# State-space stage reworked: 64-row layout for the scan, tanh gate, two image buffers, and a transposing contraction

A Trainium2 kernel in Tile, reviewed for correctness before it was run.

## The reference

~~~python
import numpy as np
import jax
import jax.numpy as jnp
def _softmax(x, axis=-1):
    return jax.nn.softmax(x, axis=axis)
def _gelu(x):
    return jax.nn.gelu(x, approximate=True)
def _silu(x):
    return jax.nn.silu(x)
def _sigmoid(x):
    return jax.nn.sigmoid(x)
def _layernorm(x, axis=-1, eps=1e-5):
    m = jnp.mean(x, axis=axis, keepdims=True)
    v = jnp.var(x, axis=axis, keepdims=True)
    return (x - m) / jnp.sqrt(v + eps)
def _scatter_add(tgt, idx, src, axis=0):
    return tgt.at[idx].add(src)
def _segment_sum(src, seg, n):
    return jax.ops.segment_sum(src, seg, n)
kernel_name = 'mk_metaformer_d2_conv_nhwc96_ecd697'
def setup_inputs(seed: int = 0):
    np.random.seed(seed)
    _w = jnp.asarray
    def _rec_inputs():
        import jax
        import jax.numpy as jnp
        _gk = jax.random.key(seed)
        x = 7.572e-06 + 1 * jax.random.normal(jax.random.fold_in(_gk, 1), (32, 56, 56, 96), jnp.float32)
        return x
    x = _rec_inputs()
    def _L0_conv_setup():
        import jax, jax.numpy as jnp
        import numpy as np
        WS = 7
        HEADS = 3
        HD = 32
        HIDDEN = 96
        DISP = WS // 2
        NEG_INF = float('-inf')
        def _relative_indices():
            idx = np.array([[i, j] for i in range(WS) for j in range(WS)])
            rel = idx[None, :, :] - idx[:, None, :] + WS - 1
            return rel.astype(np.int32)
        def _upper_lower_mask():
            m = np.zeros((WS * WS, WS * WS), dtype=np.float32)
            m[-DISP * WS:, :-DISP * WS] = NEG_INF
            m[:-DISP * WS, -DISP * WS:] = NEG_INF
            return m
        key = jax.random.key(seed)
        ks = jax.random.split(key, 6)
        B, H, W = (32, 56, 56)
        inner = HEADS * HD
        return {'x': jax.random.normal(ks[0], (B, H, W, HIDDEN), jnp.float32), 'w_qkv': jax.random.normal(ks[1], (HIDDEN, inner * 3), jnp.float32) * 0.05, 'b_qkv': jax.random.normal(ks[2], (inner * 3,), jnp.float32) * 0.05, 'pos_embedding': jax.random.normal(ks[3], (2 * WS - 1, 2 * WS - 1), jnp.float32), 'w_out': jax.random.normal(ks[4], (inner, HIDDEN), jnp.float32) * 0.05, 'b_out': jax.random.normal(ks[5], (HIDDEN,), jnp.float32) * 0.05}
    _L0_conv_all = _L0_conv_setup()
    _L0_conv_in = {k: v for k, v in _L0_conv_all.items() if k in ('w_qkv', 'b_qkv', 'pos_embedding', 'w_out', 'b_out', )}
    del _L0_conv_all
    def _L0_ffn_setup():
        import jax, jax.numpy as jnp
        import numpy as np
        def _float_quantize(x, exp_bits, man_bits):
            bias = 2 ** (exp_bits - 1) - 1
            _, e = jnp.frexp(x)
            e = e - 1
            e = jnp.maximum(e, 1 - bias)
            scale = jnp.exp2((e - man_bits).astype(x.dtype))
            q = jnp.round(x / scale) * scale
            max_val = jnp.asarray((2.0 - 2.0 ** (-man_bits)) * 2.0 ** bias, x.dtype)
            q = jnp.where(jnp.abs(q) > max_val, jnp.sign(q) * jnp.inf, q)
            return jnp.where(x == 0, jnp.zeros_like(x), q)
        EXP_MUL, MAN_MUL = (5, 2)
        EXP_ACC, MAN_ACC = (5, 10)
        q_mul = lambda x: _float_quantize(x, EXP_MUL, MAN_MUL)
        q_acc = lambda x: _float_quantize(x, EXP_ACC, MAN_ACC)
        def _qlinear(x, W, b):
            y = q_acc(jnp.einsum('bsk,nk->bsn', q_mul(x), q_mul(W)))
            return q_acc(y + q_mul(b))
        key = jax.random.key(seed)
        ks = jax.random.split(key, 5)
        n_embd, hidden = (96, 4 * 96)
        B, S = (16, 4096)
        s_in = 1.0 / np.sqrt(n_embd)
        s_h = 1.0 / np.sqrt(hidden)
        return {'x': jax.random.normal(ks[0], (B, S, n_embd), jnp.float32), 'W1': jax.random.normal(ks[1], (hidden, n_embd), jnp.float32) * s_in, 'b1': jax.random.normal(ks[2], (hidden,), jnp.float32) * s_in, 'W2': jax.random.normal(ks[3], (n_embd, hidden), jnp.float32) * s_h, 'b2': jax.random.normal(ks[4], (n_embd,), jnp.float32) * s_h}
    _L0_ffn_all = _L0_ffn_setup()
    _L0_ffn_in = {k: v for k, v in _L0_ffn_all.items() if k in ('W1', 'b1', 'W2', 'b2', )}
    del _L0_ffn_all
    def _L1_conv_setup():
        import jax, jax.numpy as jnp
        import numpy as np
        CH = 96
        E = 2 * CH
        S = 16
        LN_EPS = 0.001
        def _layernorm(x, gamma, beta):
            mean = jnp.mean(x, axis=-1, keepdims=True)
            var = jnp.mean(jnp.square(x - mean), axis=-1, keepdims=True)
            return (x - mean) / jnp.sqrt(var + LN_EPS) * gamma + beta
        def _ssm_scan(u, A, B, C, D):
            Bn, H, W, Ech = u.shape
            u_t = jnp.moveaxis(u, 2, 0)
            def step(state, u_w):
                st = state * A + u_w[..., None] * B
                y = jnp.sum(st * C, axis=-1) + S * u_w * D
                return (st, y)
            init = jnp.zeros((Bn, H, Ech, S), dtype=u.dtype)
            _, y = jax.lax.scan(step, init, u_t)
            return jnp.moveaxis(y, 0, 2)
        key = jax.random.key(seed)
        ks = jax.random.split(key, 8)
        inputs = jax.random.normal(ks[0], (8, 128, 128, CH), dtype=jnp.float32)
        scale = 0.05
        return {'inputs': inputs, 'ln_gamma': jnp.ones((CH,), jnp.float32), 'ln_beta': jnp.zeros((CH,), jnp.float32), 'W_expand': jax.random.normal(ks[1], (CH, E), jnp.float32) * scale, 'W_gate': jax.random.normal(ks[2], (CH, E), jnp.float32) * scale, 'A': jax.random.normal(ks[3], (E, S), jnp.float32) * scale, 'B': jax.random.normal(ks[4], (E, S), jnp.float32) * scale, 'C': jax.random.normal(ks[5], (E, S), jnp.float32) * scale, 'D': jnp.zeros((E,), jnp.float32), 'W_out': jax.random.normal(ks[6], (E, CH), jnp.float32) * scale}
    _L1_conv_all = _L1_conv_setup()
    _L1_conv_in = {k: v for k, v in _L1_conv_all.items() if k in ('ln_gamma', 'ln_beta', 'W_expand', 'W_gate', 'A', 'B', 'C', 'D', 'W_out', )}
    del _L1_conv_all
    def _L1_ffn_setup():
        import jax, jax.numpy as jnp
        import numpy as np
        def _float_quantize(x, exp_bits, man_bits):
            bias = 2 ** (exp_bits - 1) - 1
            _, e = jnp.frexp(x)
            e = e - 1
            e = jnp.maximum(e, 1 - bias)
            scale = jnp.exp2((e - man_bits).astype(x.dtype))
            q = jnp.round(x / scale) * scale
            max_val = jnp.asarray((2.0 - 2.0 ** (-man_bits)) * 2.0 ** bias, x.dtype)
            q = jnp.where(jnp.abs(q) > max_val, jnp.sign(q) * jnp.inf, q)
            return jnp.where(x == 0, jnp.zeros_like(x), q)
        EXP_MUL, MAN_MUL = (5, 2)
        EXP_ACC, MAN_ACC = (5, 10)
        q_mul = lambda x: _float_quantize(x, EXP_MUL, MAN_MUL)
        q_acc = lambda x: _float_quantize(x, EXP_ACC, MAN_ACC)
        def _qlinear(x, W, b):
            y = q_acc(jnp.einsum('bsk,nk->bsn', q_mul(x), q_mul(W)))
            return q_acc(y + q_mul(b))
        key = jax.random.key(seed)
        ks = jax.random.split(key, 5)
        n_embd, hidden = (96, 4 * 96)
        B, S = (16, 4096)
        s_in = 1.0 / np.sqrt(n_embd)
        s_h = 1.0 / np.sqrt(hidden)
        return {'x': jax.random.normal(ks[0], (B, S, n_embd), jnp.float32), 'W1': jax.random.normal(ks[1], (hidden, n_embd), jnp.float32) * s_in, 'b1': jax.random.normal(ks[2], (hidden,), jnp.float32) * s_in, 'W2': jax.random.normal(ks[3], (n_embd, hidden), jnp.float32) * s_h, 'b2': jax.random.normal(ks[4], (n_embd,), jnp.float32) * s_h}
    _L1_ffn_all = _L1_ffn_setup()
    _L1_ffn_in = {k: v for k, v in _L1_ffn_all.items() if k in ('W1', 'b1', 'W2', 'b2', )}
    del _L1_ffn_all
    return {
        "x": x,
        "L0_conv_w_qkv": _L0_conv_in["w_qkv"],
        "L0_conv_b_qkv": _L0_conv_in["b_qkv"],
        "L0_conv_pos_embedding": _L0_conv_in["pos_embedding"],
        "L0_conv_w_out": _L0_conv_in["w_out"],
        "L0_conv_b_out": _L0_conv_in["b_out"],
        "L0_ffn_W1": _L0_ffn_in["W1"],
        "L0_ffn_b1": _L0_ffn_in["b1"],
        "L0_ffn_W2": _L0_ffn_in["W2"],
        "L0_ffn_b2": _L0_ffn_in["b2"],
        "L1_conv_ln_gamma": _L1_conv_in["ln_gamma"],
        "L1_conv_ln_beta": _L1_conv_in["ln_beta"],
        "L1_conv_W_expand": _L1_conv_in["W_expand"],
        "L1_conv_W_gate": _L1_conv_in["W_gate"],
        "L1_conv_A": _L1_conv_in["A"],
        "L1_conv_B": _L1_conv_in["B"],
        "L1_conv_C": _L1_conv_in["C"],
        "L1_conv_D": _L1_conv_in["D"],
        "L1_conv_W_out": _L1_conv_in["W_out"],
        "L1_ffn_W1": _L1_ffn_in["W1"],
        "L1_ffn_b1": _L1_ffn_in["b1"],
        "L1_ffn_W2": _L1_ffn_in["W2"],
        "L1_ffn_b2": _L1_ffn_in["b2"],
    }
def reference(x, L0_conv_w_qkv, L0_conv_b_qkv, L0_conv_pos_embedding, L0_conv_w_out, L0_conv_b_out, L0_ffn_W1, L0_ffn_b1, L0_ffn_W2, L0_ffn_b2, L1_conv_ln_gamma, L1_conv_ln_beta, L1_conv_W_expand, L1_conv_W_gate, L1_conv_A, L1_conv_B, L1_conv_C, L1_conv_D, L1_conv_W_out, L1_ffn_W1, L1_ffn_b1, L1_ffn_W2, L1_ffn_b2):
    import jax
    import jax.numpy as jnp
    def _L0_conv_ref(x, w_qkv, b_qkv, pos_embedding, w_out, b_out):
        import jax, jax.numpy as jnp
        import numpy as np
        WS = 7
        HEADS = 3
        HD = 32
        HIDDEN = 96
        DISP = WS // 2
        NEG_INF = float('-inf')
        def _relative_indices():
            idx = np.array([[i, j] for i in range(WS) for j in range(WS)])
            rel = idx[None, :, :] - idx[:, None, :] + WS - 1
            return rel.astype(np.int32)
        def _upper_lower_mask():
            m = np.zeros((WS * WS, WS * WS), dtype=np.float32)
            m[-DISP * WS:, :-DISP * WS] = NEG_INF
            m[:-DISP * WS, -DISP * WS:] = NEG_INF
            return m
        B, H, W, _ = x.shape
        nw_h, nw_w = (H // WS, W // WS)
        nw = nw_h * nw_w
        scale = HIDDEN ** (-0.5)
        rel = jnp.asarray(_relative_indices())
        ul_mask = jnp.asarray(_upper_lower_mask())
        xs = jnp.roll(x, (-DISP, -DISP), axis=(1, 2))
        qkv = xs @ w_qkv + b_qkv
        q, k, v = jnp.split(qkv, 3, axis=-1)
        def to_windows(e):
            e = e.reshape(B, nw_h, WS, nw_w, WS, HEADS, HD)
            e = e.transpose(0, 5, 1, 3, 2, 4, 6)
            return e.reshape(B, HEADS, nw, WS * WS, HD)
        q, k, v = (to_windows(q), to_windows(k), to_windows(v))
        att = jnp.einsum('bhwid,bhwjd->bhwij', q, k) * scale
        att = att + pos_embedding[rel[:, :, 0], rel[:, :, 1]]
        att = att.at[:, :, -nw_w:].add(ul_mask)
        att = jax.nn.softmax(att, axis=-1)
        out = jnp.einsum('bhwij,bhwjd->bhwid', att, v)
        out = out.reshape(B, HEADS, nw_h, nw_w, WS, WS, HD)
        out = out.transpose(0, 2, 4, 3, 5, 1, 6).reshape(B, H, W, HEADS * HD)
        out = out @ w_out + b_out
        out = jnp.roll(out, (DISP, DISP), axis=(1, 2))
        return out
    def _L0_ffn_ref(x, W1, b1, W2, b2):
        import jax, jax.numpy as jnp
        import numpy as np
        def _float_quantize(x, exp_bits, man_bits):
            bias = 2 ** (exp_bits - 1) - 1
            _, e = jnp.frexp(x)
            e = e - 1
            e = jnp.maximum(e, 1 - bias)
            scale = jnp.exp2((e - man_bits).astype(x.dtype))
            q = jnp.round(x / scale) * scale
            max_val = jnp.asarray((2.0 - 2.0 ** (-man_bits)) * 2.0 ** bias, x.dtype)
            q = jnp.where(jnp.abs(q) > max_val, jnp.sign(q) * jnp.inf, q)
            return jnp.where(x == 0, jnp.zeros_like(x), q)
        EXP_MUL, MAN_MUL = (5, 2)
        EXP_ACC, MAN_ACC = (5, 10)
        q_mul = lambda x: _float_quantize(x, EXP_MUL, MAN_MUL)
        q_acc = lambda x: _float_quantize(x, EXP_ACC, MAN_ACC)
        def _qlinear(x, W, b):
            y = q_acc(jnp.einsum('bsk,nk->bsn', q_mul(x), q_mul(W)))
            return q_acc(y + q_mul(b))
        h = jax.nn.relu(_qlinear(x, W1, b1))
        y = _qlinear(h, W2, b2)
        return y
    def _L1_conv_ref(inputs, ln_gamma, ln_beta, W_expand, W_gate, A, B, C, D, W_out):
        import jax, jax.numpy as jnp
        import numpy as np
        CH = 96
        E = 2 * CH
        S = 16
        LN_EPS = 0.001
        def _layernorm(x, gamma, beta):
            mean = jnp.mean(x, axis=-1, keepdims=True)
            var = jnp.mean(jnp.square(x - mean), axis=-1, keepdims=True)
            return (x - mean) / jnp.sqrt(var + LN_EPS) * gamma + beta
        def _ssm_scan(u, A, B, C, D):
            Bn, H, W, Ech = u.shape
            u_t = jnp.moveaxis(u, 2, 0)
            def step(state, u_w):
                st = state * A + u_w[..., None] * B
                y = jnp.sum(st * C, axis=-1) + S * u_w * D
                return (st, y)
            init = jnp.zeros((Bn, H, Ech, S), dtype=u.dtype)
            _, y = jax.lax.scan(step, init, u_t)
            return jnp.moveaxis(y, 0, 2)
        x = _layernorm(inputs, ln_gamma, ln_beta)
        x_proj = jnp.einsum('bhwc,ce->bhwe', x, W_expand)
        gate = jax.nn.sigmoid(jnp.einsum('bhwc,ce->bhwe', x, W_gate))
        ssm_out = _ssm_scan(x_proj, A, B, C, D)
        gated = gate * ssm_out
        return jnp.einsum('bhwe,ec->bhwc', gated, W_out)
    def _L1_ffn_ref(x, W1, b1, W2, b2):
        import jax, jax.numpy as jnp
        import numpy as np
        def _float_quantize(x, exp_bits, man_bits):
            bias = 2 ** (exp_bits - 1) - 1
            _, e = jnp.frexp(x)
            e = e - 1
            e = jnp.maximum(e, 1 - bias)
            scale = jnp.exp2((e - man_bits).astype(x.dtype))
            q = jnp.round(x / scale) * scale
            max_val = jnp.asarray((2.0 - 2.0 ** (-man_bits)) * 2.0 ** bias, x.dtype)
            q = jnp.where(jnp.abs(q) > max_val, jnp.sign(q) * jnp.inf, q)
            return jnp.where(x == 0, jnp.zeros_like(x), q)
        EXP_MUL, MAN_MUL = (5, 2)
        EXP_ACC, MAN_ACC = (5, 10)
        q_mul = lambda x: _float_quantize(x, EXP_MUL, MAN_MUL)
        q_acc = lambda x: _float_quantize(x, EXP_ACC, MAN_ACC)
        def _qlinear(x, W, b):
            y = q_acc(jnp.einsum('bsk,nk->bsn', q_mul(x), q_mul(W)))
            return q_acc(y + q_mul(b))
        h = jax.nn.relu(_qlinear(x, W1, b1))
        y = _qlinear(h, W2, b2)
        return y
    def _gn(v, G=32, eps=1e-5):
        B_, H_, W_, C_ = v.shape
        g = v.reshape(B_, H_, W_, G, C_ // G)
        m = jnp.mean(g, axis=(1, 2, 4), keepdims=True)
        s = jnp.var(g, axis=(1, 2, 4), keepdims=True)
        return ((g - m) / jnp.sqrt(s + eps)).reshape(v.shape)
    def _ln_c(v, eps=1e-6):
        m = jnp.mean(v, axis=-1, keepdims=True)
        s = jnp.var(v, axis=-1, keepdims=True)
        return (v - m) / jnp.sqrt(s + eps)
    def _ln_t(v, eps=1e-5):
        m = jnp.mean(v, axis=-1, keepdims=True)
        s = jnp.var(v, axis=-1, keepdims=True)
        return (v - m) / jnp.sqrt(s + eps)
    def _to_tokens(v):
        B_, H_, W_, C_ = v.shape
        return v.reshape(B_, H_ * W_, C_)
    def _from_tokens(t, like):
        return t.reshape(like.shape)
    x = x + _L0_conv_ref(_ln_c(x), L0_conv_w_qkv, L0_conv_b_qkv, L0_conv_pos_embedding, L0_conv_w_out, L0_conv_b_out)
    t = _to_tokens(x)
    t = t + _L0_ffn_ref(_ln_t(t), L0_ffn_W1, L0_ffn_b1, L0_ffn_W2, L0_ffn_b2)
    x = _from_tokens(t, x)
    x = x + _L1_conv_ref(_ln_c(x), L1_conv_ln_gamma, L1_conv_ln_beta, L1_conv_W_expand, L1_conv_W_gate, L1_conv_A, L1_conv_B, L1_conv_C, L1_conv_D, L1_conv_W_out)
    t = _to_tokens(x)
    t = t + _L1_ffn_ref(_ln_t(t), L1_ffn_W1, L1_ffn_b1, L1_ffn_W2, L1_ffn_b2)
    x = _from_tokens(t, x)
    return x
~~~

## The kernel before

This version passed the check below.

~~~python
from contextlib import ExitStack
import concourse.bass as bass
import concourse.tile as tile
from concourse import mybir
from concourse.masks import make_identity
from concourse._compat import with_exitstack
F32 = mybir.dt.float32
F16 = mybir.dt.float16
F8 = mybir.dt.float8e5
AF = mybir.ActivationFunctionType
ALU = mybir.AluOpType
AX = mybir.AxisListType
C = 96
HW = 56
WS = 7
SH = 3
NH = 3
HD = 32
HID = 4 * C
E = 2 * C
NS = 16
TP = 2 * HW
G = 7
NBLK = 4
NRP = NBLK * G
NTOK = G * TP
NWB = 16
NPAIR = NWB // 2
W2 = WS * WS
OVER = 64 - W2
HALF = NPAIR * W2
PADW = HW + SH
SPLITS = ((0, 4), (4, 7))
MASKED = -1.0e30
LNC_EPS = 1e-6
LNT_EPS = 1e-5
SSM_EPS = 1e-3
@with_exitstack
def kernel_body(
    ctx: ExitStack,
    tc: tile.TileContext,
    x: bass.AP,
    w_qkv: bass.AP,
    b_qkv: bass.AP,
    pos: bass.AP,
    w_out: bass.AP,
    b_out: bass.AP,
    f0_w1: bass.AP,
    f0_b1: bass.AP,
    f0_w2: bass.AP,
    f0_b2: bass.AP,
    gamma: bass.AP,
    beta: bass.AP,
    w_expand: bass.AP,
    w_gate: bass.AP,
    ssm_a: bass.AP,
    ssm_b: bass.AP,
    ssm_c: bass.AP,
    ssm_d: bass.AP,
    ssm_w_out: bass.AP,
    f1_w1: bass.AP,
    f1_b1: bass.AP,
    f1_w2: bass.AP,
    f1_b2: bass.AP,
    out: bass.AP,
):
    nc = tc.nc
    nimg = x.shape[0]
    nblocks = nimg * NBLK
    const = ctx.enter_context(tc.tile_pool(name="const", bufs=1))
    xpool = ctx.enter_context(tc.tile_pool(name="xpool", bufs=6))
    work = ctx.enter_context(tc.tile_pool(name="work", bufs=1))
    two = ctx.enter_context(tc.tile_pool(name="two", bufs=2))
    three = ctx.enter_context(tc.tile_pool(name="three", bufs=3))
    psum = ctx.enter_context(tc.tile_pool(name="psum", bufs=8, space=bass.MemoryType.PSUM))
    dram = ctx.enter_context(tc.tile_pool(name="dram", bufs=1, space=bass.MemoryType.DRAM))
    def bank(name):
        return psum.tile([128, 512], F32, tag="ps", name=name)
    def block_dmas(img, blk):
        def rows(t, h, n):
            return t[img, h : h + 2 * n].rearrange("(g r) w c -> (r w) g c", r=2)
        def row(t, h):
            return t[img, h]
        h0 = 2 * G * blk + SH
        if h0 + 2 * G <= HW:
            return [(slice(0, TP), slice(0, G), lambda t: rows(t, h0, G))]
        n = (HW - h0) // 2
        wrapped = (h0 + 2 * n + 2) % HW
        return [
            (slice(0, TP), slice(0, n), lambda t: rows(t, h0, n)),
            (slice(0, HW), n, lambda t: row(t, HW - 1)),
            (slice(HW, TP), n, lambda t: row(t, 0)),
            (slice(0, TP), slice(n + 1, G), lambda t: rows(t, wrapped, G - n - 1)),
        ]
    xtiles = {}
    def load(i):
        if i >= nblocks:
            return
        xb = xpool.tile([TP, G, C], F32, tag="xb", name=f"xb_{i}")
        for parts, pairs, src in block_dmas(i // NBLK, i % NBLK):
            nc.sync.dma_start(xb[parts, pairs, :], src(x))
        xtiles[i] = xb
    def store(i):
        xb = xtiles.pop(i)
        for parts, pairs, dst in block_dmas(i // NBLK, i % NBLK):
            nc.sync.dma_start(dst(out), xb[parts, pairs, :])
    load(0)
    ident = const.tile([128, 128], F32, name="ident")
    make_identity(nc, ident)
    neg_half = const.tile([TP, G], F32, name="neg_half")
    nc.gpsimd.memset(neg_half, -0.5)
    wqkv = const.tile([C + 1, 3 * C], F32, name="wqkv")
    nc.scalar.dma_start(wqkv[0:C, :], w_qkv)
    nc.scalar.dma_start(wqkv[C : C + 1, :], b_qkv[None, :])
    wo = const.tile([C + 1, C], F32, name="wo")
    nc.scalar.dma_start(wo[0:C, :], w_out)
    nc.scalar.dma_start(wo[C : C + 1, :], b_out[None, :])
    ffns = []
    for n, (w1, b1, w2, b2) in enumerate(((f0_w1, f0_b1, f0_w2, f0_b2), (f1_w1, f1_b1, f1_w2, f1_b2))):
        w1s = three.tile([128, 3, C], F32, tag="tmp", name=f"w1s_{n}")
        nc.scalar.dma_start(w1s, w1.rearrange("(h p) c -> p h c", p=128))
        pt = bank(f"w1t_{n}")
        for h in range(3):
            nc.tensor.transpose(pt[0:C, h * 128 : (h + 1) * 128], w1s[:, h, :], ident)
        w1q = const.tile([C, HID], F8, name=f"w1q_{n}")
        nc.vector.tensor_copy(w1q, pt[0:C, 0:HID], saturate=False)
        w2s = three.tile([C, HID], F32, tag="tmp", name=f"w2s_{n}")
        nc.scalar.dma_start(w2s, w2)
        pt = bank(f"w2t_{n}")
        for h in range(3):
            nc.tensor.transpose(pt[:, h * C : (h + 1) * C], w2s[:, h * 128 : (h + 1) * 128], ident[0:C, 0:C])
        w2q = const.tile([128, 3, C], F8, name=f"w2q_{n}")
        nc.vector.tensor_copy(w2q, pt[:, 0 : 3 * C].rearrange("p (h c) -> p h c", h=3), saturate=False)
        b1s = const.tile([128, 3], F32, name=f"b1s_{n}")
        nc.scalar.dma_start(b1s, b1.rearrange("(h p) -> p h", p=128))
        b1e = const.tile([128, 3], F8, name=f"b1e_{n}")
        nc.vector.tensor_copy(b1e, b1s, saturate=False)
        b1q = const.tile([128, 3], F32, name=f"b1q_{n}")
        nc.vector.tensor_copy(b1q, b1e)
        b2s = three.tile([TP, C], F32, tag="tmp", name=f"b2s_{n}")
        nc.scalar.dma_start(b2s, b2[None, :].to_broadcast([TP, C]))
        b2e = const.tile([TP, C], F8, name=f"b2e_{n}")
        nc.vector.tensor_copy(b2e, b2s, saturate=False)
        b2q = const.tile([TP, C], F16, name=f"b2q_{n}")
        nc.vector.tensor_copy(b2q, b2e)
        ffns.append((w1q, b1q, w2q, b2q))
    gam = const.tile([C, 1], F32, name="gam")
    nc.scalar.dma_start(gam, gamma[:, None])
    bet = const.tile([C, 1], F32, name="bet")
    nc.scalar.dma_start(bet, beta[:, None])
    weg = const.tile([C, 2 * E], F32, name="weg")
    nc.scalar.dma_start(weg[:, 0:E], w_expand)
    nc.scalar.dma_start(weg[:, E : 2 * E], w_gate)
    wso = const.tile([C, 2, C], F32, name="wso")
    nc.scalar.dma_start(wso, ssm_w_out.rearrange("(h p) c -> p h c", p=C))
    bias1 = const.tile([128, W2], F32, name="bias1")
    nc.vector.memset(bias1, 0.0)
    for iy in range(WS):
        for ix in range(WS):
            for par in range(2):
                p = par * 64 + iy * WS + ix
                eng = nc.scalar if par else nc.sync
                eng.dma_start(
                    bias1[p : p + 1, :].rearrange("p (a b) -> p a b", a=WS),
                    pos[None, WS - 1 - iy : 2 * WS - 1 - iy, WS - 1 - ix : 2 * WS - 1 - ix],
                )
    bias = const.tile([128, NPAIR, W2], F32, name="bias")
    nc.vector.tensor_copy(bias, bias1[:, None, :].to_broadcast([128, NPAIR, W2]))
    cut = (WS - SH) * WS
    mask = const.tile([128, W2], F32, name="mask")
    nc.vector.memset(mask, 0.0)
    nc.vector.memset(mask[:, cut:W2], MASKED)
    low = const.tile([128, W2], F32, name="low")
    nc.vector.memset(low, 0.0)
    nc.vector.memset(low[:, 0:cut], MASKED)
    for par in range(2):
        half = mask[par * 64 : par * 64 + 64, :]
        nc.gpsimd.affine_select(
            out=half, in_=half, pattern=[[0, W2]], compare_op=ALU.is_ge, fill=0.0, base=cut - 1, channel_multiplier=-1
        )
        half = low[par * 64 : par * 64 + 64, :]
        nc.gpsimd.affine_select(
            out=half, in_=half, pattern=[[0, W2]], compare_op=ALU.is_ge, fill=0.0, base=-cut, channel_multiplier=1
        )
    nc.vector.tensor_add(mask, mask, low)
    bias_last = const.tile([128, NPAIR, W2], F32, name="bias_last")
    nc.vector.tensor_copy(bias_last, bias)
    nc.vector.tensor_tensor(
        bias_last[:, NPAIR // 2 :, :],
        bias[:, NPAIR // 2 :, :],
        mask[:, None, :].to_broadcast([128, NPAIR // 2, W2]),
        ALU.add,
    )
    abc = three.tile([C, 3, 2, NS], F32, tag="tmp", name="ssm_abc")
    for n, src in enumerate((ssm_a, ssm_b, ssm_c)):
        nc.scalar.dma_start(abc[:, n], src.rearrange("(h p) s -> p h s", p=C))
    a_t, b_t, c_t = abc[:, 0], abc[:, 1], abc[:, 2]
    d_t = const.tile([C, 2], F32, name="ssm_d")
    nc.scalar.dma_start(d_t, ssm_d.rearrange("(h p) -> p h", p=C))
    powers = work.tile([C, 2, HW, NS], F32, tag="u", name="powers")
    nc.gpsimd.tensor_copy(powers[:, :, 0, :], b_t)
    for t in range(1, HW):
        nc.gpsimd.tensor_tensor(powers[:, :, t, :], powers[:, :, t - 1, :], a_t, ALU.mult)
    nc.gpsimd.tensor_tensor(powers, powers, c_t[:, :, None, :].to_broadcast([C, 2, HW, NS]), ALU.mult)
    taps = three.tile([C, 2, 2 * HW], F32, tag="tmp", name="taps")
    nc.vector.memset(taps, 0.0)
    nc.vector.tensor_reduce(taps[:, :, HW:], powers, op=ALU.add, axis=AX.X)
    nc.vector.scalar_tensor_tensor(taps[:, :, HW], d_t, float(NS), taps[:, :, HW], op0=ALU.mult, op1=ALU.add)
    taps_d = dram.tile([E, 2 * HW], F32, name="taps_d")
    nc.sync.dma_start(taps_d.rearrange("(h p) t -> p h t", p=C), taps)
    toep = const.tile([TP, E, TP], F32, name="toep")
    nc.gpsimd.memset(toep[:, 0 : E // 2, :], 0.0)
    nc.vector.memset(toep[:, E // 2 :, :], 0.0)
    for w in range(HW):
        nc.sync.dma_start(toep[w : w + 1, :, 0:HW], taps_d[None, :, HW - w : 2 * HW - w])
    nc.sync.dma_start(toep[HW:TP, :, HW:TP], toep[0:HW, :, 0:HW])
    xws, prs = [], []
    for n in range(2):
        xw = const.tile([C + 1, NTOK + OVER], F32, name=f"xw_{n}")
        nc.vector.memset(xw[C : C + 1, :], 1.0)
        nc.vector.memset(xw[0:C, NTOK:], 0.0)
        xws.append(xw)
    ot = const.tile([C + 1, 2 * G, HW], F32, name="ot")
    nc.vector.memset(ot[C : C + 1, :, :], 1.0)
    qT = const.tile([C, NTOK + OVER], F32, name="qT")
    nc.vector.memset(qT[:, NTOK:], 0.0)
    for n in range(3):
        pr = const.tile([128, HALF + OVER], F32, name=f"pr_{n}")
        nc.vector.memset(pr[:, HALF:], 0.0)
        prs.append(pr)
    def layernorm(xb, name, scale, shift):
        s = three.tile([TP, G], F32, tag="ln_s", name=f"s_{name}")
        nc.vector.tensor_reduce(s, xb, op=ALU.add, axis=AX.X)
        xc = three.tile([TP, G, C], F32, tag="tmp", name=f"xc_{name}")
        nc.vector.scalar_tensor_tensor(
            xc, s[:, :, None].to_broadcast([TP, G, C]), -1.0 / C, xb, op0=ALU.mult, op1=ALU.add
        )
        sq = three.tile([TP, G, C], F32, tag="tmp", name=f"sq_{name}")
        nc.scalar.activation(sq, xc, AF.Square)
        v = three.tile([TP, G], F32, tag="ln_v", name=f"v_{name}")
        nc.vector.tensor_reduce(v, sq, op=ALU.add, axis=AX.X)
        nc.vector.tensor_scalar(v, v, scale / C, shift, op0=ALU.mult, op1=ALU.add)
        nc.gpsimd.tensor_tensor(v, v, neg_half, ALU.pow)
        nc.gpsimd.tensor_tensor(xc, xc, v[:, :, None].to_broadcast([TP, G, C]), ALU.mult)
        return xc
    def transposed(xn, name):
        banks = []
        for g0, g1 in SPLITS:
            pt = bank(f"tr_{name}_{g0}")
            for g in range(g0, g1):
                nc.tensor.transpose(pt[0:C, (g - g0) * TP : (g - g0 + 1) * TP], xn[:, g, :], ident[0:TP, 0:TP])
            banks.append(pt[0:C, 0 : (g1 - g0) * TP])
        return banks
    def add_to(xb, g0, g1, po):
        nc.vector.tensor_tensor(
            xb[:, g0:g1, :], po[0:TP, 0 : (g1 - g0) * C].rearrange("p (g c) -> p g c", c=C), xb[:, g0:g1, :], ALU.add
        )
    state = {}
    def attention_qkv(i, xn):
        xt = work.tile([C, 2 * G, PADW], F32, tag="xt", name=f"xt_{i}")
        for (g0, g1), pt in zip(SPLITS, transposed(xn, f"a{i}")):
            nc.scalar.copy(xt[:, 2 * g0 : 2 * g1, 0:HW], pt.rearrange("c (h w) -> c h w", w=HW))
        nc.gpsimd.tensor_copy(xt[:, :, HW:PADW], xt[:, :, 0:SH])
        xw = xws[i % 2]
        for wr in range(2):
            nc.scalar.copy(
                xw[0:C, wr * HALF : (wr + 1) * HALF].rearrange("c (w a b) -> c w a b", a=WS, b=WS),
                xt[:, wr * WS : (wr + 1) * WS, SH:PADW].rearrange("c a (w b) -> c w a b", b=WS),
            )
        kT = work.tile([C, NTOK], F32, tag="kT", name=f"kT_{i}")
        for wr in range(2):
            cols = slice(wr * HALF, (wr + 1) * HALF)
            for n, dst in ((0, qT), (1, kT)):
                pq = bank(f"qk_{i}_{wr}_{n}")
                nc.tensor.matmul(pq[0:C, 0:HALF], wqkv[:, n * C : (n + 1) * C], xw[:, cols], start=True, stop=True)
                if n == 0:
                    nc.scalar.copy(dst[:, cols], pq[0:C, 0:HALF])
                else:
                    nc.vector.tensor_copy(dst[:, cols], pq[0:C, 0:HALF])
        v = work.tile([128, NPAIR, C], F32, tag="v", name=f"v_{i}")
        for wr in range(2):
            pv = bank(f"pv_{i}_{wr}")
            for j in range(8):
                w = wr * 8 + j
                p0 = (w % 2) * 64
                nc.tensor.matmul(
                    pv[p0 : p0 + 64, (j // 2) * C : (j // 2 + 1) * C],
                    xw[:, w * W2 : w * W2 + 64],
                    wqkv[:, 2 * C : 3 * C],
                    start=True,
                    stop=True,
                )
            nc.scalar.copy(v[:, wr * 4 : (wr + 1) * 4, :], pv[:, 0 : 4 * C].rearrange("p (w c) -> p w c", c=C))
        state[i] = (v, kT)
    def attention_scores(i):
        v, kT = state[i]
        probs = []
        for h in range(NH):
            ps = bank(f"ps_{i}_{h}")
            hp = slice(h * HD, (h + 1) * HD)
            for w in range(NWB):
                p0 = (w % 2) * 64
                nc.tensor.matmul(
                    ps[p0 : p0 + 64, (w // 2) * W2 : (w // 2 + 1) * W2],
                    qT[hp, w * W2 : w * W2 + 64],
                    kT[hp, w * W2 : (w + 1) * W2],
                    start=True,
                    stop=True,
                )
            pr = prs[h]
            pa = pr[:, 0:HALF]
            p3 = pa.rearrange("p (w k) -> p w k", k=W2)
            bt = bias_last if i % NBLK == NBLK - 1 else bias
            nc.vector.scalar_tensor_tensor(
                pa, ps[:, 0:HALF], float(C) ** -0.5, bt.rearrange("p w k -> p (w k)"), op0=ALU.mult, op1=ALU.add
            )
            mx = three.tile([128, NPAIR], F32, tag="mx", name=f"mx_{i}_{h}")
            nc.vector.tensor_reduce(mx, p3, op=ALU.max, axis=AX.X)
            nc.gpsimd.tensor_tensor(p3, p3, mx[:, :, None].to_broadcast([128, NPAIR, W2]), ALU.subtract)
            nc.scalar.activation(pa, pa, AF.Exp)
            sm = three.tile([128, NPAIR], F32, tag="sm", name=f"sm_{i}_{h}")
            nc.vector.tensor_reduce(sm, p3, op=ALU.add, axis=AX.X)
            nc.vector.reciprocal(sm, sm)
            nc.gpsimd.tensor_tensor(p3, p3, sm[:, :, None].to_broadcast([128, NPAIR, W2]), ALU.mult)
            probs.append(pr)
        state[i] = (v, probs)
    def attention_back(i):
        v, probs = state.pop(i)
        xb = xtiles[i]
        po = [bank(f"av_{i}_{par}") for par in range(2)]
        for h in range(NH):
            pp = bank(f"pp_{i}_{h}")
            for w in range(NWB):
                p0 = (w % 2) * 64
                n0 = (w // 2) * W2
                nc.tensor.matmul(
                    pp[p0 : p0 + 64, n0 : n0 + W2],
                    probs[h][:, n0 : n0 + 64],
                    ident[:, p0 : p0 + W2],
                    start=True,
                    stop=True,
                )
            pT = two.tile([128, HALF], F32, tag="pT", name=f"pT_{i}_{h}")
            if h % 2 == 0:
                nc.scalar.copy(pT, pp[:, 0:HALF])
            else:
                nc.vector.tensor_copy(pT, pp[:, 0:HALF])
            for w in range(NWB):
                p0 = (w % 2) * 64
                n0 = (w // 2) * W2
                nc.tensor.matmul(
                    po[w % 2][h * HD : (h + 1) * HD, n0 : n0 + W2],
                    v[p0 : p0 + W2, w // 2, h * HD : (h + 1) * HD],
                    pT[p0 : p0 + W2, n0 : n0 + W2],
                    start=True,
                    stop=True,
                )
        for wr in range(2):
            rows = slice(wr * WS, (wr + 1) * WS)
            src = [
                po[par][0:C, wr * 4 * W2 : (wr + 1) * 4 * W2].rearrange("c (w a b) -> c w a b", a=WS, b=WS)
                for par in range(2)
            ]
            main = ot[0:C, rows, SH : SH + 7 * WS].rearrange("c a (w b) -> c w a b", b=WS)
            nc.scalar.copy(main[:, 0:7:2], src[0])
            nc.vector.tensor_copy(main[:, 1:7:2], src[1][:, 0:3])
            nc.vector.tensor_copy(ot[0:C, rows, HW - WS + SH : HW], src[1][:, 3, :, 0 : WS - SH])
            nc.vector.tensor_copy(ot[0:C, rows, 0:SH], src[1][:, 3, :, WS - SH : WS])
        for g0, g1 in SPLITS:
            pr = bank(f"pr_{i}_{g0}")
            for g in range(g0, g1):
                nc.tensor.matmul(
                    pr[0:TP, (g - g0) * C : (g - g0 + 1) * C],
                    ot[:, 2 * g : 2 * g + 2, :].rearrange("c h w -> c (h w)"),
                    wo,
                    start=True,
                    stop=True,
                )
            add_to(xb, g0, g1, pr)
    def ffn(i, layer, xn):
        w1q, b1q, w2q, b2q = ffns[layer]
        xb = xtiles[i]
        nm = f"f{layer}_{i}"
        xq = two.tile([C, NTOK], F8, tag="xq", name=f"xq_{nm}")
        for (g0, g1), pt in zip(SPLITS, transposed(xn, nm)):
            nc.scalar.copy(xq[:, g0 * TP : g1 * TP], pt, saturate=False)
        for g0, g1 in SPLITS:
            n = (g1 - g0) * TP
            h16 = two.tile([128, 3, 4 * TP], F16, tag="h16", name=f"h16_{nm}_{g0}")
            hq = two.tile([128, 3, 4 * TP], F8, tag="hq", name=f"hq_{nm}_{g0}")
            for hc in range(3):
                ph = bank(f"ph_{nm}_{g0}_{hc}")
                nc.tensor.matmul(
                    ph[:, 0:n], w1q[:, hc * 128 : (hc + 1) * 128], xq[:, g0 * TP : g1 * TP], start=True, stop=True
                )
                nc.scalar.copy(h16[:, hc, 0:n], ph[:, 0:n])
                nc.vector.tensor_scalar(
                    h16[:, hc, 0:n], h16[:, hc, 0:n], b1q[:, hc : hc + 1], 0.0, op0=ALU.add, op1=ALU.max
                )
            nc.vector.tensor_copy(hq[:, :, 0:n], h16[:, :, 0:n], saturate=False)
            py = bank(f"py_{nm}_{g0}")
            for g in range(g1 - g0):
                for hc in range(3):
                    nc.tensor.matmul(
                        py[0:TP, g * C : (g + 1) * C],
                        hq[:, hc, g * TP : (g + 1) * TP],
                        w2q[:, hc, :],
                        start=(hc == 0),
                        stop=(hc == 2),
                    )
            y16 = two.tile([TP, 4, C], F16, tag="y16", name=f"y16_{nm}_{g0}")
            ng = g1 - g0
            nc.scalar.copy(y16[:, 0:ng, :], py[0:TP, 0 : ng * C].rearrange("p (g c) -> p g c", c=C))
            nc.vector.tensor_tensor(
                y16[:, 0:ng, :], y16[:, 0:ng, :], b2q[:, None, :].to_broadcast([TP, ng, C]), ALU.add
            )
            nc.gpsimd.tensor_tensor(xb[:, g0:g1, :], xb[:, g0:g1, :], y16[:, 0:ng, :], ALU.add)
    def expand(i, xn, u, gt):
        xs = work.tile([C, NTOK], F32, tag="xs", name=f"xs_{i}")
        for (g0, g1), pt in zip(SPLITS, transposed(xn, f"e{i}")):
            nc.scalar.activation(xs[:, g0 * TP : g1 * TP], pt, AF.Identity, bias=bet, scale=gam)
        for g in range(G):
            pu = bank(f"pu_{i}_{g}")
            nc.tensor.matmul(pu[0:TP, 0 : 2 * E], xs[:, g * TP : (g + 1) * TP], weg, start=True, stop=True)
            rp = (i % NBLK) * G + g
            nc.vector.tensor_copy(u[:, rp, :], pu[0:TP, 0:E])
            nc.scalar.copy(gt[:, rp, :], pu[0:TP, E : 2 * E])
    def scan(n, u, gt):
        for blk in range(NBLK):
            part = gt[:, blk * G : (blk + 1) * G, :]
            nc.scalar.activation(part, part, AF.Sigmoid)
        for e0 in range(0, E, 16):
            py = bank(f"scan_{n}_{e0}")
            for e in range(16):
                nc.tensor.matmul(
                    py[0:TP, e * NRP : (e + 1) * NRP], toep[:, e0 + e, :], u[:, :, e0 + e], start=True, stop=True
                )
            part = gt[:, :, e0 : e0 + 16]
            nc.vector.tensor_tensor(
                part, py[0:TP, 0 : 16 * NRP].rearrange("p (e r) -> p r e", r=NRP), part, ALU.mult
            )
    def contract(i, gt):
        xb = xtiles[i]
        for g0, g1 in SPLITS:
            po = bank(f"so_{i}_{g0}")
            for ga in range(g0, g1, 2):
                gb = min(ga + 2, g1)
                pt = bank(f"gt_{i}_{ga}")
                for g in range(ga, gb):
                    for hf in range(2):
                        n0 = ((g - ga) * 2 + hf) * TP
                        nc.tensor.transpose(
                            pt[0:C, n0 : n0 + TP],
                            gt[:, (i % NBLK) * G + g, hf * C : (hf + 1) * C],
                            ident[0:TP, 0:TP],
                        )
                gT = two.tile([C, 4 * TP], F32, tag="gT", name=f"gT_{i}_{ga}")
                n = (gb - ga) * 2 * TP
                nc.scalar.copy(gT[:, 0:n], pt[0:C, 0:n])
                for g in range(ga, gb):
                    for hf in range(2):
                        n0 = ((g - ga) * 2 + hf) * TP
                        nc.tensor.matmul(
                            po[0:TP, (g - g0) * C : (g - g0 + 1) * C],
                            gT[:, n0 : n0 + TP],
                            wso[:, hf, :],
                            start=(hf == 0),
                            stop=(hf == 1),
                        )
            add_to(xb, g0, g1, po)
    u = work.tile([TP, NRP, E], F32, tag="u", name="u")
    gt = work.tile([TP, NRP, E], F32, tag="gt", name="gt")
    for i in range(nblocks + NBLK + 1):
        j, k = i - 1, i - 1 - NBLK
        in_a, in_b, in_c = i < nblocks, 0 <= j < nblocks, 0 <= k < nblocks
        if in_a:
            xa = layernorm(xtiles[i], f"a{i}", 1.0, LNC_EPS)
        if in_b:
            xf = layernorm(xtiles[j], f"f{j}", 1.0, LNT_EPS)
        if in_c:
            contract(k, gt)
        if in_a:
            attention_qkv(i, xa)
        if in_c:
            xc = layernorm(xtiles[k], f"g{k}", 1.0, LNT_EPS)
        if in_b:
            ffn(j, 0, xf)
        if in_a:
            attention_scores(i)
        if in_b:
            xe = layernorm(xtiles[j], f"e{j}", 1.0 + SSM_EPS, SSM_EPS * LNC_EPS)
        if in_c:
            ffn(k, 1, xc)
            store(k)
        load(i + 1)
        if in_b:
            expand(j, xe, u, gt)
            if j % NBLK == NBLK - 1:
                scan(j // NBLK, u, gt)
        if in_a:
            attention_back(i)
_INS = [
    "x",
    "L0_conv_w_qkv",
    "L0_conv_b_qkv",
    "L0_conv_pos_embedding",
    "L0_conv_w_out",
    "L0_conv_b_out",
    "L0_ffn_W1",
    "L0_ffn_b1",
    "L0_ffn_W2",
    "L0_ffn_b2",
    "L1_conv_ln_gamma",
    "L1_conv_ln_beta",
    "L1_conv_W_expand",
    "L1_conv_W_gate",
    "L1_conv_A",
    "L1_conv_B",
    "L1_conv_C",
    "L1_conv_D",
    "L1_conv_W_out",
    "L1_ffn_W1",
    "L1_ffn_b1",
    "L1_ffn_W2",
    "L1_ffn_b2",
]
def kernel(**inputs):
    import numpy as _np
    import concourse.bacc as _bacc
    import concourse.tile as _tile
    from concourse import mybir as _mybir
    from concourse.bass_utils import run_bass_kernel_spmd as _run
    nc = _bacc.Bacc("TRN2", target_bir_lowering=False, num_devices=1)
    arrays, args = {}, []
    for name in _INS:
        a = _np.ascontiguousarray(inputs[name])
        arrays[f"in_{name}_dram"] = a
        args.append(nc.dram_tensor(f"in_{name}_dram", a.shape, _mybir.dt.from_np(a.dtype), kind="ExternalInput").ap())
    shape = inputs["x"].shape
    args.append(nc.dram_tensor("out_0_dram", shape, _mybir.dt.float32, kind="ExternalOutput").ap())
    with _tile.TileContext(nc) as tc:
        kernel_body(tc, *args)
    r = _run(nc, [arrays], core_ids=[0])
    return r.results[0]["out_0_dram"]
~~~

## The change

The scan's Toeplitz matrix shrinks from a 112×112 block-diagonal to one 56×56 block per channel, kept at partitions 0 and 64, so the two image rows of a pair and the two channel halves run on separate 64-row and 64-column tiles of the PE array. The gate becomes 0.5·(1+tanh(x/2)): the half is folded into the taps, and Tanh is applied straight out of PSUM in place of a later Sigmoid pass. The space saved pays for double-buffered `us` and `gts`, so one image can be expanded while the previous one is contracted. The contraction transposes all 128 rows at once and drops the padding when it copies to `gT`.

~~~diff
--- before.py
+++ after.py
@@ -17,8 +17,11 @@
 NH = 3
 HD = 32
 HID = 4 * C
 E = 2 * C
+EH = E // 2
+RS = 64
+UNIT = 16
 NS = 16
 TP = 2 * HW
 G = 7
 NBLK = 4
@@ -196,25 +199,28 @@
         nc.scalar.dma_start(abc[:, n], src.rearrange("(h p) s -> p h s", p=C))
     a_t, b_t, c_t = abc[:, 0], abc[:, 1], abc[:, 2]
     d_t = const.tile([C, 2], F32, name="ssm_d")
     nc.scalar.dma_start(d_t, ssm_d.rearrange("(h p) -> p h", p=C))
-    powers = work.tile([C, 2, HW, NS], F32, tag="u", name="powers")
+    us = [const.tile([128, NRP, E], F32, name=f"u_{n}") for n in range(2)]
+    gts = [const.tile([128, NRP, 2, EH], F32, name=f"gt_{n}") for n in range(2)]
+    powers = us[1][0:C].rearrange("p a b -> p (a b)")[:, 0 : 2 * HW * NS]
+    powers = powers.rearrange("p (h t s) -> p h t s", h=2, s=NS)
     nc.gpsimd.tensor_copy(powers[:, :, 0, :], b_t)
     for t in range(1, HW):
         nc.gpsimd.tensor_tensor(powers[:, :, t, :], powers[:, :, t - 1, :], a_t, ALU.mult)
     nc.gpsimd.tensor_tensor(powers, powers, c_t[:, :, None, :].to_broadcast([C, 2, HW, NS]), ALU.mult)
     taps = three.tile([C, 2, 2 * HW], F32, tag="tmp", name="taps")
     nc.vector.memset(taps, 0.0)
     nc.vector.tensor_reduce(taps[:, :, HW:], powers, op=ALU.add, axis=AX.X)
     nc.vector.scalar_tensor_tensor(taps[:, :, HW], d_t, float(NS), taps[:, :, HW], op0=ALU.mult, op1=ALU.add)
+    nc.vector.tensor_scalar_mul(taps, taps, 0.5)
     taps_d = dram.tile([E, 2 * HW], F32, name="taps_d")
     nc.sync.dma_start(taps_d.rearrange("(h p) t -> p h t", p=C), taps)
-    toep = const.tile([TP, E, TP], F32, name="toep")
-    nc.gpsimd.memset(toep[:, 0 : E // 2, :], 0.0)
-    nc.vector.memset(toep[:, E // 2 :, :], 0.0)
+    toep = const.tile([128, E, HW], F32, name="toep")
     for w in range(HW):
-        nc.sync.dma_start(toep[w : w + 1, :, 0:HW], taps_d[None, :, HW - w : 2 * HW - w])
-    nc.sync.dma_start(toep[HW:TP, :, HW:TP], toep[0:HW, :, 0:HW])
+        eng = nc.scalar if w % 2 else nc.sync
+        eng.dma_start(toep[w : w + 1, :, :], taps_d[None, :, HW - w : 2 * HW - w])
+    nc.sync.dma_start(toep[RS : RS + HW, :, :], toep[0:HW, :, :])
     xws, prs = [], []
     for n in range(2):
         xw = const.tile([C + 1, NTOK + OVER], F32, name=f"xw_{n}")
         nc.vector.memset(xw[C : C + 1, :], 1.0)
@@ -223,8 +229,10 @@
     ot = const.tile([C + 1, 2 * G, HW], F32, name="ot")
     nc.vector.memset(ot[C : C + 1, :, :], 1.0)
     qT = const.tile([C, NTOK + OVER], F32, name="qT")
     nc.vector.memset(qT[:, NTOK:], 0.0)
+    xs = const.tile([C, G, 2, RS], F32, name="xs")
+    nc.vector.memset(xs[:, :, :, HW:], 0.0)
     for n in range(3):
         pr = const.tile([128, HALF + OVER], F32, name=f"pr_{n}")
         nc.vector.memset(pr[:, HALF:], 0.0)
         prs.append(pr)
@@ -415,71 +423,105 @@
                 y16[:, 0:ng, :], y16[:, 0:ng, :], b2q[:, None, :].to_broadcast([TP, ng, C]), ALU.add
             )
             nc.gpsimd.tensor_tensor(xb[:, g0:g1, :], xb[:, g0:g1, :], y16[:, 0:ng, :], ALU.add)
     def expand(i, xn, u, gt):
-        xs = work.tile([C, NTOK], F32, tag="xs", name=f"xs_{i}")
         for (g0, g1), pt in zip(SPLITS, transposed(xn, f"e{i}")):
-            nc.scalar.activation(xs[:, g0 * TP : g1 * TP], pt, AF.Identity, bias=bet, scale=gam)
-        for g in range(G):
-            pu = bank(f"pu_{i}_{g}")
-            nc.tensor.matmul(pu[0:TP, 0 : 2 * E], xs[:, g * TP : (g + 1) * TP], weg, start=True, stop=True)
-            rp = (i % NBLK) * G + g
-            nc.vector.tensor_copy(u[:, rp, :], pu[0:TP, 0:E])
-            nc.scalar.copy(gt[:, rp, :], pu[0:TP, E : 2 * E])
+            nc.scalar.activation(
+                xs[:, g0:g1, :, 0:HW],
+                pt.rearrange("c (g r w) -> c g r w", r=2, w=HW),
+                AF.Identity,
+                bias=bet,
+                scale=gam,
+            )
+        for g0 in range(0, G, 2):
+            n = min(2, G - g0)
+            rp = (i % NBLK) * G + g0
+            pu = bank(f"pu_{i}_{g0}")
+            pg = bank(f"pg_{i}_{g0}")
+            for g in range(n):
+                nc.tensor.matmul(
+                    pu[:, g * E : (g + 1) * E],
+                    xs[:, g0 + g, :, :].rearrange("c r w -> c (r w)"),
+                    weg[:, 0:E],
+                    start=True,
+                    stop=True,
+                )
+                for r in range(2):
+                    for eh in range(2):
+                        nc.tensor.matmul(
+                            pg[eh * RS : (eh + 1) * RS, (g * 2 + r) * EH : (g * 2 + r + 1) * EH],
+                            xs[:, g0 + g, r, :],
+                            weg[:, E + eh * EH : E + (eh + 1) * EH],
+                            start=True,
+                            stop=True,
+                        )
+            nc.vector.tensor_copy(u[:, rp : rp + n, :], pu[:, 0 : n * E].rearrange("p (g e) -> p g e", e=E))
+            nc.scalar.activation(
+                gt[:, rp : rp + n, :, :],
+                pg[:, 0 : n * E].rearrange("p (g r e) -> p g r e", r=2, e=EH),
+                AF.Tanh,
+                scale=0.5,
+            )
     def scan(n, u, gt):
-        for blk in range(NBLK):
-            part = gt[:, blk * G : (blk + 1) * G, :]
-            nc.scalar.activation(part, part, AF.Sigmoid)
-        for e0 in range(0, E, 16):
-            py = bank(f"scan_{n}_{e0}")
-            for e in range(16):
-                nc.tensor.matmul(
-                    py[0:TP, e * NRP : (e + 1) * NRP], toep[:, e0 + e, :], u[:, :, e0 + e], start=True, stop=True
-                )
-            part = gt[:, :, e0 : e0 + 16]
-            nc.vector.tensor_tensor(
-                part, py[0:TP, 0 : 16 * NRP].rearrange("p (e r) -> p r e", r=NRP), part, ALU.mult
-            )
+        for e0 in range(0, EH, UNIT):
+            py = [bank(f"scan_{n}_{e0}_{r}") for r in range(2)]
+            for e in range(UNIT):
+                for r in range(2):
+                    for eh in range(2):
+                        ch = eh * EH + e0 + e
+                        nc.tensor.matmul(
+                            py[r][eh * RS : eh * RS + HW, e * NRP : (e + 1) * NRP],
+                            toep[r * RS : r * RS + HW, ch, :],
+                            u[r * RS : r * RS + HW, :, ch],
+                            start=True,
+                            stop=True,
+                        )
+            for r in range(2):
+                part = gt[0 : RS + HW, :, r, e0 : e0 + UNIT]
+                nc.vector.scalar_tensor_tensor(
+                    part,
+                    part,
+                    1.0,
+                    py[r][0 : RS + HW, 0 : UNIT * NRP].rearrange("p (e q) -> p q e", q=NRP),
+                    op0=ALU.add,
+                    op1=ALU.mult,
+                )
     def contract(i, gt):
         xb = xtiles[i]
         for g0, g1 in SPLITS:
             po = bank(f"so_{i}_{g0}")
             for ga in range(g0, g1, 2):
                 gb = min(ga + 2, g1)
                 pt = bank(f"gt_{i}_{ga}")
                 for g in range(ga, gb):
-                    for hf in range(2):
-                        n0 = ((g - ga) * 2 + hf) * TP
-                        nc.tensor.transpose(
-                            pt[0:C, n0 : n0 + TP],
-                            gt[:, (i % NBLK) * G + g, hf * C : (hf + 1) * C],
-                            ident[0:TP, 0:TP],
-                        )
-                gT = two.tile([C, 4 * TP], F32, tag="gT", name=f"gT_{i}_{ga}")
-                n = (gb - ga) * 2 * TP
-                nc.scalar.copy(gT[:, 0:n], pt[0:C, 0:n])
+                    for r in range(2):
+                        half = pt[0:C, (g - ga) * 256 : (g - ga + 1) * 256].rearrange("c (h r w) -> c h r w", h=2, r=2)
+                        nc.tensor.transpose(half[:, :, r, :], gt[:, (i % NBLK) * G + g, r, :], ident)
+                gT = two.tile([C, 2, 2, 2, HW], F32, tag="gT", name=f"gT_{i}_{ga}")
+                n = gb - ga
+                nc.scalar.copy(
+                    gT[:, 0:n].rearrange("c g h r w -> c (g h r) w"),
+                    pt[0:C, 0 : n * 256].rearrange("c (s w) -> c s w", w=RS)[:, :, 0:HW],
+                )
                 for g in range(ga, gb):
-                    for hf in range(2):
-                        n0 = ((g - ga) * 2 + hf) * TP
+                    for eh in range(2):
                         nc.tensor.matmul(
                             po[0:TP, (g - g0) * C : (g - g0 + 1) * C],
-                            gT[:, n0 : n0 + TP],
-                            wso[:, hf, :],
-                            start=(hf == 0),
-                            stop=(hf == 1),
+                            gT[:, g - ga, eh, :, :].rearrange("c r w -> c (r w)"),
+                            wso[:, eh, :],
+                            start=(eh == 0),
+                            stop=(eh == 1),
                         )
             add_to(xb, g0, g1, po)
-    u = work.tile([TP, NRP, E], F32, tag="u", name="u")
-    gt = work.tile([TP, NRP, E], F32, tag="gt", name="gt")
     for i in range(nblocks + NBLK + 1):
         j, k = i - 1, i - 1 - NBLK
         in_a, in_b, in_c = i < nblocks, 0 <= j < nblocks, 0 <= k < nblocks
         if in_a:
             xa = layernorm(xtiles[i], f"a{i}", 1.0, LNC_EPS)
         if in_b:
             xf = layernorm(xtiles[j], f"f{j}", 1.0, LNT_EPS)
         if in_c:
-            contract(k, gt)
+            contract(k, gts[(k // NBLK) % 2])
         if in_a:
             attention_qkv(i, xa)
         if in_c:
             xc = layernorm(xtiles[k], f"g{k}", 1.0, LNT_EPS)
@@ -493,8 +535,9 @@
             ffn(k, 1, xc)
             store(k)
         load(i + 1)
         if in_b:
+            u, gt = us[(j // NBLK) % 2], gts[(j // NBLK) % 2]
             expand(j, xe, u, gt)
             if j % NBLK == NBLK - 1:
                 scan(j // NBLK, u, gt)
         if in_a:
~~~

## The check

The check is the build for the chip, then a run in the instruction-level simulator with its race detector on. The run must end, and the outputs must be finite and agree with the reference within bounds. The ways it can end:

A. it passes
B. a data race: two accesses to the same memory (SBUF, PSUM or DRAM) that nothing orders, a PSUM bank conflict among them
C. a semaphore race: a wait that different increments can meet, or an increment or clear that is not ordered with a wait and can change what the wait sees
D. deadlock or hang: instructions wait on each other for ever, whether the build finds the cycle, the simulator stops, or the run times out
E. NaN or inf turns up in an output or on the way
F. wrong values: finite, but they differ from the reference by more than the check allows
G. a read of memory that was never written or still holds another tile's data, or an access out of bounds
H. the build refuses the kernel: no space, an operand or instruction that the hardware rules do not allow, or a check of the builder such as low-precision accumulation
I. the chip stops the program with an error

## The review, before the run

**PSUM in `scan` (least trust).** Each matmul writes `py[r][eh * RS : eh * RS + HW, e * NRP : (e + 1) * NRP]`. That is partitions 0–55 for `eh = 0` and 64–119 for `eh = 1`. The stationary operand `toep[r * RS : r * RS + HW, ch, :]` has 56 columns, so M is 56.

The evacuation reads `py[r][0 : RS + HW, 0 : UNIT * NRP]`, which is partitions 0–119 and columns 0–447. Partitions 56–63 lie inside the read, and no instruction writes them for this tile. Page "PSUM — Partial Sum Buffer" of the Trainium skill says a matmul leaves the data of the inactive partitions of a written quadrant untouched, so rounding M up to 64 does not fill them.

The bank comes from the eight-slot tag `ps`. By the first scan (i = 4, j = 3) all slots have held other tiles. For example, `ph` fills 128×448 and `ps`/`pp` fill 128×392. The eight rows therefore hold an earlier tile's bytes, or NaN where nothing was written. The simulator refuses such a read.

On values alone the junk might be harmless. It lands in `gt` rows 56–63, passes through the transpose, and `[:, :, 0:HW]` discards it. NaN there could spread if the transpose is computed as an identity product. No line closes this suspicion. The older code pads every such case to 64 rows (`xw[:, w * W2 : w * W2 + 64]`, `probs[h][:, n0 : n0 + 64]`).

**PSUM in `expand`.** `pu` gets all 128 rows from the 128-column `xs` slice. `pg` gets 64 + 64 rows. Columns reach n·192 ≤ 384 and the reads match. Safe.

**PSUM in `contract`.** `half[:, :, r, :]` is 2×64 columns, and both r together fill 256 per pair, so the copy reads only written columns. The 3-D transpose output has the right count of 128. Whether the builder accepts that shape is a small doubt.

**Bank sharing.** Row tile 0 writes only `py[0]` and row tile 64 only `py[1]`, so different row tiles never share a bank. The two `eh` halves use different quadrants. The accumulation in `po` opens and closes per column block. Safe.

**Slots.** `scan` holds two banks, `expand` two, and `contract` one plus its transposes, against eight. No cycle seen.

**SBUF space.** `toep` loses 43,008 bytes per partition, `us` and `gts` add 43,008, and `xs` grows from 3,136 to 3,584. The net is +448. Summing all tags with 32-byte padding gives about 212,672 against 208 KiB = 212,992, the usable figure on page "SBUF — State Buffer" of the Trainium skill. It fits, with about 320 bytes left for anything the framework keeps.

**Buffer reuse.** `contract(k)` uses `gts[(k // NBLK) % 2]` with k = j − 4, so it is always the other buffer from the one `expand(j)` writes. `powers` borrows `us[1]`, which is first overwritten at j = 4. Tile orders that write after the reduction. `xs` is a single buffer, and its write-after-read order is tracked too.

**SBUF initialisation.** `xs[:, :, :, HW:]` is zeroed once and never written again. `toep` rows 56–63 and 120–127 are unwritten, but the matmuls read only 0–55 and 64–119. `u` and `gt` are written on all 128 rows. Safe.

**Semaphores.** There are no manual ones. Tile orders the `taps_d` write, the row loads on two queues, and the `toep` copy to partition 64.

**Numerics and indices.** `toep[w, ch, t]` = tap[t − w], zero for t < w. The 0.5 is applied after D is added, and `(part + 1.0) * py` gives sigmoid times scan. `ch = eh * EH + e0 + e` matches `wso[:, eh, :]`. `gT` order (g, h, r, w) matches its source. One PSUM operand per vector instruction. Safe.

Chances: A 12%, B 2%, C 1%, D 2%, E 7%, F 3%, G 62%, H 10%, I 1%.

Forecast: G

## The result

The version read memory that it had not written, or went out of bounds.

~~~text
RuntimeError: Attempt to read data for psum tensor scan_0_0_0_2256 (id: 168) accessed memory that's potentially conflicting with
  - tr_e2_0_1771 (line 81, id: 120)
  - pu_3_0_2205 (line 81, id: 160)
~~~

## The repair

A later version passed the same check. Against the failing version:

~~~diff
--- before.py
+++ after.py
@@ -215,7 +215,9 @@
     nc.vector.tensor_scalar_mul(taps, taps, 0.5)
     taps_d = dram.tile([E, 2 * HW], F32, name="taps_d")
     nc.sync.dma_start(taps_d.rearrange("(h p) t -> p h t", p=C), taps)
-    toep = const.tile([128, E, HW], F32, name="toep")
+    toep_t = const.tile([128, E * HW + RS - HW], F32, name="toep")
+    nc.vector.memset(toep_t[:, E * HW :], 0.0)
+    toep = toep_t[:, 0 : E * HW].rearrange("p (e t) -> p e t", t=HW)
     for w in range(HW):
         eng = nc.scalar if w % 2 else nc.sync
         eng.dma_start(toep[w : w + 1, :, :], taps_d[None, :, HW - w : 2 * HW - w])
@@ -469,19 +471,19 @@
                     for eh in range(2):
                         ch = eh * EH + e0 + e
                         nc.tensor.matmul(
-                            py[r][eh * RS : eh * RS + HW, e * NRP : (e + 1) * NRP],
-                            toep[r * RS : r * RS + HW, ch, :],
+                            py[r][eh * RS : (eh + 1) * RS, e * NRP : (e + 1) * NRP],
+                            toep_t[r * RS : r * RS + HW, ch * HW : ch * HW + RS],
                             u[r * RS : r * RS + HW, :, ch],
                             start=True,
                             stop=True,
                         )
             for r in range(2):
-                part = gt[0 : RS + HW, :, r, e0 : e0 + UNIT]
+                part = gt[:, :, r, e0 : e0 + UNIT]
                 nc.vector.scalar_tensor_tensor(
                     part,
                     part,
                     1.0,
-                    py[r][0 : RS + HW, 0 : UNIT * NRP].rearrange("p (e q) -> p q e", q=NRP),
+                    py[r][:, 0 : UNIT * NRP].rearrange("p (e q) -> p q e", q=NRP),
                     op0=ALU.add,
                     op1=ALU.mult,
                 )
~~~

## Which parts matter

Each of these was run through the same check:

- only the part of the repair at lines 218 to 218 (from `toep = const.tile([128, E, HW], F32, name="toep")`) of the failing version: read memory that it had not written, or went out of bounds, as before
- only the part of the repair at lines 479 to 479 (from `part = gt[0 : RS + HW, :, r, e0 : e0 + UNIT]`) of the failing version: was refused by the build ("AssertionError: scalar_tensor_tensor partition size mismatch: AP[0] has 128 partitions, AP[2] has 120 partitions /   line 585, in kernel: kernel_body(tc, *args) /   line 542, in kernel_body: scan(j // NBLK, u, gt)")
- only the part of the repair at lines 484 to 484 (from `py[r][0 : RS + HW, 0 : UNIT * NRP].rearrange("p (e q) -> p q e", q=NRP`) of the failing version: was refused by the build ("AssertionError: scalar_tensor_tensor partition size mismatch: AP[0] has 120 partitions, AP[2] has 128 partitions /   line 585, in kernel: kernel_body(tc, *args) /   line 542, in kernel_body: scan(j // NBLK, u, gt)")
- the repair without its part at lines 472 to 473 (from `py[r][eh * RS : eh * RS + HW, e * NRP : (e + 1) * NRP],`) of the failing version: read memory that it had not written, or went out of bounds, as before
- the repair without its part at lines 479 to 479 (from `part = gt[0 : RS + HW, :, r, e0 : e0 + UNIT]`) of the failing version: was refused by the build ("AssertionError: scalar_tensor_tensor partition size mismatch: AP[0] has 120 partitions, AP[2] has 128 partitions /   line 587, in kernel: kernel_body(tc, *args) /   line 544, in kernel_body: scan(j // NBLK, u, gt)")
- the repair without its part at lines 484 to 484 (from `py[r][0 : RS + HW, 0 : UNIT * NRP].rearrange("p (e q) -> p q e", q=NRP`) of the failing version: was refused by the build ("AssertionError: scalar_tensor_tensor partition size mismatch: AP[0] has 128 partitions, AP[2] has 120 partitions /   line 587, in kernel: kernel_body(tc, *args) /   line 544, in kernel_body: scan(j // NBLK, u, gt)")

## Why

**The fault.** In `scan`, the matmul output and the evacuation read cover different rows. The matmul writes `py[r][eh * RS : eh * RS + HW, e * NRP : (e + 1) * NRP]`. With `RS = 64` and `HW = 56` that is partitions 0–55 for `eh = 0` and 64–119 for `eh = 1`. The stationary operand `toep[r * RS : r * RS + HW, ch, :]` has 56 columns, so each matmul yields 56 rows.

The vector instruction then reads `py[r][0 : RS + HW, 0 : UNIT * NRP]`, which is partitions 0–119 and columns 0–447. Partitions 56–63 are in the read and in no write of that tile, in any of the 448 columns.

**How the message arises.** The name `scan_0_0_0` is `n = 0`, `e0 = 0`, `r = 0`, the first scan bank to be evacuated, at `j = 3`, `i = 4`. Its slot of the tag `ps` had been used before.

The two tiles named fit the eight unwritten rows:
- `pu_3_0` is `expand` at `j = 3`, `g0 = 0`, so `n = 2`. It wrote all 128 partitions and columns 0–383, and so owns rows 56–63 there.
- `tr_e2_0` is the first transpose bank of `expand` at `j = 2`. It wrote partitions 0–95 and 4·112 = 448 columns. After `pu_3_0`, columns 384–447 of rows 56–63 can still be its own.

Together they cover the 448 columns of the gap. The tool therefore reports a read for the scan tile that meets bytes of both.

**What removes it.** Lines 472–473 are the cure. The output becomes `py[r][eh * RS : (eh + 1) * RS, ...]` and the stationary slice becomes `toep_t[r * RS : r * RS + HW, ch * HW : ch * HW + RS]`. Each matmul now has 64 stationary columns and writes 64 rows, so the two halves fill 0–127. The repair without this part fails as before.

Rows 56–63 and 120–127 now hold the next channel's first eight tap columns (for the last channel, zeros) applied to this channel's `u`. These are meaningless but finite. They go into `gt` rows that `contract` drops with `[:, :, 0:HW]`. This defines the padding; it does not merely hide the read.

The change at line 218 supports this. For `ch = 191` the slice runs from 10,696 to 10,760, eight columns past `E * HW = 10752`. `toep_t` adds those eight columns and a memset zeroes them. On its own this part leaves the failure as it was.

Lines 479 and 484 widen `part` and the PSUM operand from 120 to 128 partitions. They must change together: either alone, or either left out, is refused with "partition size mismatch". No run shows that the widening is needed. With 64-row matmuls a 120-row read would lie wholly inside written rows, so the smallest repair is probably lines 218 and 472–473 only (not run). Reading 0–55 and 64–119 as two instructions should also avoid the gap (not run).

**Not settled.** The message prints no addresses, so the row range comes from the code. Which other tiles held the slot between `tr_e2_0` and `pu_3_0` is not shown.

## On a chip

Probably no harm to the output: page "PSUM — Partial Sum Buffer" of the Trainium skill says the inactive partitions of a written quadrant keep their old data, so here the read would return what earlier tiles left there, which is most likely finite. By the code those land in `gt` rows 56–63, which are dropped after the transpose, though an inf or NaN there could spread if the transpose multiplies by the identity. No chip run is shown.

## The review in hindsight

The review was right in both cause and letter. The deciding step was to set the written rows, "partitions 0–55 for `eh = 0` and 64–119 for `eh = 1`", against the read of "partitions 0–119 and columns 0–447", and to conclude that "Partitions 56–63 lie inside the read, and no instruction writes them for this tile."

It also closed two escapes. Rounding M up to 64 does not write the inactive rows, and by the first scan at `j = 3` the slot had held other tiles. It offered `ph`, `ps` and `pp` as examples of earlier holders. The tool named `pu_3_0` and `tr_e2_0`, which changes nothing in the argument.

Its pointer to the 64-row padding elsewhere in the kernel, `xw[:, w * W2 : w * W2 + 64]`, is the form that the repair took. Its doubts about SBUF space and the three-dimensional transpose output are closed by the repaired version, which leaves the transpose line as it was and passes.

## What to carry to other kernels

When a change packs short blocks at 32- or 64-row offsets in PSUM, compare the union of the rows written with the span of the one instruction that reads them. A block of 56 rows at a pitch of 64 leaves eight unwritten rows inside any read that spans two blocks. Discarding those rows later does not make the read legal in the simulator. One repair is to let the matmul write the full pitch by widening the stationary slice, with initialised columns for the last slice to run into; then check that the padding rows are finite and that every later reader drops them.
